# A change to a kernel

A Trainium2 kernel in raw Bass. Each change is traced through the code before it is run; then its result is given, and at the end why.

## The inputs

From the reference program:

~~~python
kernel_name = 'mk_adaln_ffn_d1_seqx_r4_c4f3bc'
~~~

The reference program's inputs, by name, type and shape:

~~~text
x: float32 [8, 256, 512]
cond_2048: float32 [8, 512]
L0_cond_W_ih: float32 [512, 1536]
L0_cond_W_hh: float32 [512, 1536]
L0_cond_b_ih: float32 [1536]
L0_cond_b_hh: float32 [1536]
L0_ffn_w_gate: float32 [512, 8]
L0_ffn_w_gate_up: float32 [8, 512, 512]
L0_ffn_w_down: float32 [8, 256, 512]
L0_ffn_w_sh_gate_up: float32 [512, 2048]
L0_ffn_w_sh_down: float32 [1024, 512]
~~~

## The kernel

This version passes the check below.

~~~python
from contextlib import ExitStack
import numpy as np
import concourse.bass as bass
from concourse import mybir
ALU = mybir.AluOpType
ACT = mybir.ActivationFunctionType
AX = mybir.AxisListType
F32 = mybir.dt.float32
F16 = mybir.dt.float16
U32 = mybir.dt.uint32
U8 = mybir.dt.uint8
P = 128
B, T, D = 8, 256, 512
KC = 4
E = 8
TB = 32
NBLK = T // TB
N = TB * B
SUB = 16
CH = 2048
NCHUNK = 24
A_SH = 2.0 ** -64
A_RT = 2.0 ** -74
CB = 1024.0
QUOTA = 3700.0
QUOTA_F = 3050.0
CATCH_UP = 3600.0
WINDOW_0 = 2500.0
WINDOW = 2000.0
WINDOW_A = 2600.0
EARLY = 9
LOAD_STEPS = 4
X_STEPS = 3
X_STEPS_2 = 2
WINDOW_S = 2900.0
NEV = 4
ARENA = 212832
BLOCKS = [(32 * k, 32) for k in range(8)]
class Flow:
    def __init__(self, nc, ctx):
        self.nc, self.ctx = nc, ctx
        self.q = {k: [] for k in ("pe", "dve", "act", "sp")}
        self.count = {}
        self.sems = {}
    def sem(self, name):
        self.sems[name] = self.ctx.enter_context(self.nc.semaphore(name))
        self.count[name] = 0
        return name
    def op(self, eng, fn, waits=(), post=None, by=1):
        if post is not None:
            self.count[post] += by
        self.q[eng].append((tuple(w for w in waits if w is not None), fn, post, by))
        return (post, self.count[post]) if post is not None else None
    def play(self, eng, e):
        met = {}
        for waits, fn, post, by in self.q[eng]:
            need = {}
            for s, v in waits:
                need[s] = max(need.get(s, 0), v)
            for s, v in need.items():
                if met.get(s, 0) < v:
                    e.wait_ge(self.sems[s], v)
                    met[s] = v
            ins = fn(e)
            if post is not None:
                ins.then_inc(self.sems[post], by)
def adaln_ffn(nc, x, h0, wih, whh, bih, bhh, wr, wgu, wd, ident, iota, y):
    with ExitStack() as ctx:
        f = Flow(nc, ctx)
        def psum(name):
            return ctx.enter_context(nc.psum_tensor(name, [P, 512], F32))
        arena = ctx.enter_context(nc.sbuf_tensor("arena", [P, ARENA], U8))
        gi_d = nc.dram_tensor("gi_scratch", [NBLK, P, 12, N], F32)
        def view(off, n, dt):
            size = 2 if dt == F16 else 4
            return arena[:, off:off + n * size].bitcast(dt)
        psG = psum("psG")
        psM = psum("psM")
        psU = [psum("psU0"), psum("psU1")]
        psD = [psum(f"psD{i}") for i in range(4)]
        SHIFT = 2
        W_HH, W_GU, W_D = 0, 12, 60
        W_IH = 72
        X_MAX = W_GU + SHIFT + 16
        D_MAX = W_GU + SHIFT + 32
        U0 = 87 * CH
        def raw(slot, n):
            return view(slot * CH, n * 512, F32)
        def half(slot, part):
            return view(slot * CH + part * 1024, 512, F16)
        gi_2 = view(U0 + 8192, 3072, F32).rearrange("p (s f n) -> p s f n", s=2, f=12)
        hb = [view(U0 + 4096 * k, 2048, F16).rearrange("p (s c n) -> p s c n", s=2, c=KC) for k in range(2)]
        gi = [view(U0 + 8192 + 6144 * k, 1536, F32).rearrange("p (f n) -> p f n", f=12) for k in range(2)]
        xy = view(U0 + 20480, 1024, F32).rearrange("p (c n) -> p c n", c=KC)
        xp_raw = U0 + 20480
        XS = [U0 + 4096, U0 + 24576]
        ev = [view(o, 256, F32) for o in (71 * CH, 71 * CH + 1024, 86 * CH, 86 * CH + 1024)]
        X = [view(o, 256, F32) for o in (U0 + 24576, U0 + 25600, 86 * CH)]
        AH = [view(o, 512, F16).rearrange("p (s n) -> p s n", s=2) for o in (U0 + 26624, U0 + 27648, 86 * CH + 1024)]
        g0 = U0 + 28672
        Tt = view(g0, 576, F32).rearrange("p (f m) -> p f m", f=12)
        g0 += 2304
        Hs, zh, qq, zc, nc1 = [view(g0 + 128 * k, 32, F32) for k in range(5)]
        h0f = qq
        g0 += 640
        Uv = view(g0, 96, F32)
        g0 += 384
        c0 = g0
        idf = view(c0, 128, F32)
        cT = view(c0, 256, F16)
        idh = view(c0 + 512, 128, F16)
        sc = view(c0 + 768, 32, F32)
        iot = view(c0 + 896, 8, F32)
        bi = view(c0 + 928, 12, F32)
        bh = view(c0 + 976, 12, F32)
        bs = view(c0 + 1024, 12, F32)
        wr_h = view(c0 + 1072, 64, F16).rearrange("p (s n) -> p s n", s=2)
        hst = [view(c0 + 1200 + 256 * k, 128, F16).rearrange("p (c q n) -> p c q n", q=4, c=KC) for k in range(2)]
        mx = view(c0 + 1712, 48, F32)
        gcol = view(c0 + 1904, 16, F32)
        rt = view(c0 + 1968, 128, F32)
        wr_raw = rt[:, 0:32]
        cmb = view(c0 + 2480, 32, F16).rearrange("p (t s e) -> p t s e", t=2, s=2)
        idx = view(c0 + 2544, 16, U32)
        sel = view(c0 + 2608, 8, F16)
        assert c0 + 2624 <= ARENA
        for n_ in ("ld_i", "ld_a", "ld_x0", "ld_x1", "ld_ih0", "ld_ih1", "ld_hh0", "ld_hh1", "ld_e0", "ld_e1", "ld_l0", "ld_l1",
                   *(f"ld_gu{q}" for q in range(6)), *(f"ld_d{q}" for q in range(3)), "ld_gi0",
                   "ld_gi1", "ld_xy", "ld_xp", "st_y", "prep_v", "prep_a", "prep_p", "gi_p", "gi_a",
                   "gru_p", "gru_v", "gru_a", "ffn_p", "ffn_v", "ffn_a"):
            f.sem(n_)
        for k in range(NEV):
            f.sem(f"st_gi{k}")
        def ld(out, in_, post, *waits):
            return f.op("sp", lambda e: e.dma_start(out, in_), waits, post, 16)
        def pv(fn, *waits):
            return f.op("dve", fn, waits, "prep_v")
        def pa(fn, *waits):
            return f.op("act", fn, waits, "prep_a")
        def col(k):
            return sc[:, k:k + 1]
        (PX0, PIH, PHH, PR, PH, PX1, PX, PGU, PD) = range(9)
        SX0, SIH, SHH, SR, SH_, SX1, SX, SGU, SD = range(10, 19)
        (C_SH, C_TR, C_TN, C_GI0, C_GI1, C_GI, C_IR, C_MIR, C_TG, C_OUT, C_T0, C_T1) = range(20, 32)
        def piece(w, dst, first, n, sem, *waits):
            return ld(raw(dst, n), w[:, 512 * first:512 * (first + n)], sem, *waits)
        v_xp, v_xs, v_gi_piece, v_st = {}, {}, {}, {}
        now, at = [-X_STEPS], {}
        def load_xp(p):
            at[("x", p)] = now[0] if p == 1 else now[0] + (X_STEPS if now[0] < 8 else X_STEPS_2)
            v_xp[p] = ld(view(xp_raw, 1024, F32), x[:, 1024 * p:1024 * (p + 1)], "ld_xp", v_xs.get(p - 1))
        v_i = ld(idf, ident, "ld_i")
        load_xp(0)
        v_ihl = [piece(wih, W_IH + SHIFT + 6 * q, 6 * q, 6, f"ld_ih{q}") for q in range(2)]
        v_hhl = [piece(whh, W_HH + SHIFT + 6 * q, 6 * q, 6, f"ld_hh{q}") for q in range(2)]
        for out, src in ((h0f, h0), (wr_raw, wr), (iot, iota), (bi, bih), (bh, bhh)):
            v_a = ld(out, src, "ld_a")
        def rowmax(out, in_, *waits):
            return pv(lambda e: e.tensor_reduce(out, in_, AX.X, ALU.max, apply_absolute_value=True), *waits)
        def rowsum(out, in_, *waits):
            return pa(lambda e: e.activation(in_, in_, ACT.Abs, accum_out=out), *waits)
        def spread(k0, nk, *dep):
            v = f.op("pe", lambda e: e.matmul(psM[0:nk, 0:128], gcol[:, k0:k0 + nk], idf[:, :], start=True, stop=True),
                     (*dep, v_i), "prep_p")
            v = pv(lambda e: e.tensor_reduce(mx[0:nk, 40:41], psM[0:nk, 0:128], AX.X, ALU.max), v)
            v = f.op("pe", lambda e: e.matmul(psM[:, 0:nk], mx[0:nk, 40:41].broadcast_to([nk, 128]), idf[0:nk, 0:nk],
                                              start=True, stop=True), (v,), "prep_p")
            return pv(lambda e: e.tensor_scalar(sc[:, k0:k0 + nk], psM[:, 0:nk], 2.0 ** -40, None, ALU.max), v)
        def floors(k0, nk, v):
            bits = sc[:, k0:k0 + nk].bitcast(U32)
            v = pv(lambda e: e.tensor_scalar(bits, bits, 0x7F800000, None, ALU.bitwise_and), v)
            v = pv(lambda e: e.reciprocal(sc[:, 10 + k0:10 + k0 + nk], sc[:, k0:k0 + nk]), v)
            return pv(lambda e: e.tensor_scalar(sc[:, 10 + k0:10 + k0 + nk], sc[:, 10 + k0:10 + k0 + nk],
                                                2.0 ** 14, None, ALU.mult), v)
        def prod(out, a, b, k, v):
            return pv(lambda e: e.scalar_tensor_tensor(out=col(out), in0=col(a), scalar=k, in1=col(b),
                                                       op0=ALU.mult, op1=ALU.mult), v)
        v_z = [pv(lambda e, k=k: e.memset(hst[k], 0.0)) for k in range(2)][-1]
        v_x0 = rowmax(gcol[:, PX0:PX0 + 1], view(xp_raw, 1024, F32), v_xp[0])
        rowmax(mx[:, 41:42], raw(W_IH + SHIFT, 6), v_ihl[0])
        v_ihm = pa(lambda e: e.activation(raw(W_D + 1, 3), raw(W_IH + SHIFT + 9, 3), ACT.Abs, accum_out=mx[:, 42:43]), v_ihl[1])
        v = rowmax(mx[:, 43:44], raw(W_IH + SHIFT + 6, 3), v_ihl[1])
        v = rowmax(gcol[:, PIH:PIH + 1], mx[:, 41:44], v, v_ihm)
        v = spread(PX0, 2, v)
        v_sc = floors(PX0, 2, v)
        def split(src, hi, lo, scale, *waits):
            v = pa(lambda e: e.activation(hi, src, ACT.Copy, scale=scale), *waits)
            return pv(lambda e: e.scalar_tensor_tensor(out=lo, in0=src, scalar=scale, in1=hi,
                                                       op0=ALU.mult, op1=ALU.subtract), v)
        def split_row(base, n, scale, dep, v):
            old = [v] * SHIFT
            for k in range(n):
                old.append(split(raw(base + SHIFT + k, 1), half(base + k, 0), half(base + k, 1), scale, dep(k), old[k]))
                yield old[-1]
        def x_raw(k):
            return view(xp_raw + CH * k, 512, F32)
        def x_half(p, k, part):
            return view(XS[p % 2] + CH * k + 1024 * part, 512, F16)
        for k in range(2):
            v_xs[0] = split(x_raw(k), x_half(0, k, 0), x_half(0, k, 1), col(SX0), v_xp[0], v_sc)
        load_xp(1)
        v_xl = [piece(x, X_MAX + 6 * q, 4 + 6 * q, 6, f"ld_x{q}") for q in range(2)]
        ih_split = split_row(W_IH, 12, col(SIH), lambda k: v_ihl[k // 6], v_sc)
        v_ihs = {k: next(ih_split) for k in range(8)}
        v_late = [piece(wd, D_MAX + 8 * q, EARLY + 8 * q, (8, 7)[q], f"ld_l{q}") for q in range(2)]
        v_gu = {q: piece(wgu, W_GU + SHIFT + 8 * q, 8 * q, 8, f"ld_gu{q}") for q in range(2)}
        v_t0 = prod(C_T0, PX0, PIH, 2.0 ** -28, v_sc)
        v_bias = {}
        c3 = lambda a: a.rearrange("p (c b) -> p c b", b=B)
        class Splits:
            def __init__(self, n, aps, scale, dep, start, done):
                self.n, self.aps, self.scale, self.dep, self.done = n, aps, scale, dep, done
                self.low = [start] * SHIFT
                self.high = []
            def ahead(self):
                k = len(self.high)
                if k < self.n and k < len(self.low) and self.dep(k) is not None:
                    src, hi, _ = self.aps(k)
                    self.high.append(pa(lambda e: e.activation(hi, src, ACT.Copy, scale=self.scale),
                                        *self.dep(k), self.low[k]))
                    return True
            def follow(self):
                k = len(self.low) - SHIFT
                src, hi, lo = self.aps(k)
                self.low.append(pv(lambda e: e.scalar_tensor_tensor(out=lo, in0=src, scalar=self.scale, in1=hi,
                                                                    op0=ALU.mult, op1=ALU.subtract), self.high[k]))
                self.done(k, self.low[-1])
            def ready(self):
                return len(self.low) - SHIFT < len(self.high)
            def over(self):
                return len(self.low) - SHIFT == self.n
        def in_place(base):
            return lambda k: (raw(base + SHIFT + k, 1), half(base + k, 0), half(base + k, 1))
        PROD = ((0, 0), (0, 1), (1, 0))
        act_now = []
        late_dve = []
        ew = []
        work = []
        act_work = []
        urgent = []
        gi_ps = [psU[0], psU[1], *psD]
        v_ev, v_evs, made = {}, {}, []
        def input_gates(p):
            while p not in v_xs:
                yield None
            for fc in range(12):
                n = 12 * p + fc
                ps = gi_ps[n % 6][:, 0:N]
                while n >= 6 and n - 6 not in v_ev:
                    yield None
                for c in range(KC):
                    for i, (px, pw) in enumerate(PROD):
                        w_ap = half(W_IH + fc // 4 * 4 + c, pw)[:, (fc % 4) * 128:(fc % 4) * 128 + 128]
                        x_ap = x_half(p, c // 2, px)[:, (c % 2) * 256:(c % 2) * 256 + 256]
                        st, sp_ = (c == 0 and i == 0), (c == KC - 1 and i == 2)
                        r = f.op("pe", lambda e, ps=ps, w_ap=w_ap, x_ap=x_ap, st=st, sp_=sp_:
                                 e.matmul(ps, w_ap, x_ap, start=st, stop=sp_),
                                 (v_ihs[fc // 4 * 4 + 3], v_xs[p], v_ev.get(n - 6)) if st else (), "gi_p" if sp_ else None)
                        yield 109.0
                def evacuate(n=n, fc=fc, ps=ps, r=r):
                    if p == 0:
                        o_ap, i_ap, free = gi_2[:, :, fc], ps.rearrange("p (s n) -> p s n", s=2), None
                    else:
                        o_ap, i_ap, free = ev[n % NEV], ps, v_evs.get(n - NEV)
                    cg = col((C_GI0, C_GI1, C_GI)[min(p, 2)])
                    if p == 0 and fc % 2:
                        v_ev[n] = pv(lambda e: e.tensor_scalar(o_ap, i_ap, cg, bs[:, fc:fc + 1], ALU.mult, ALU.add),
                                     r, v_bias[0])
                    else:
                        v_ev[n] = f.op("act", lambda e: e.activation(o_ap, i_ap, ACT.Identity, bias=bs[:, fc:fc + 1],
                                                                     scale=cg), (r, v_bias[min(p, 2)], free), "gi_a")
                    if p:
                        v_evs[n] = ld(gi_d[p, :, fc, :], ev[n % NEV], f"st_gi{n % NEV}", v_ev[n])
                        v_st.setdefault(p, []).append(v_evs[n])
                act_now.append(evacuate)
                made.append(n)
            v_gi_piece[p] = r
            if p + 2 < NBLK:
                split_x(p + 2)
            if p == NBLK - 1:
                while len(v_st.get(p, ())) < 12:
                    yield None
                stored = [w for q in v_st.values() for w in q]
                v_gi_read.extend((v_ev[12 * NBLK - 1], r, *stored[-4:]))
                while not v_gus:
                    yield None
                for q in range(3):
                    at[("d", q)] = now[0] + 2 + q
                    v_d[q] = piece(wd, W_D + SHIFT + EARLY + 5 * q, EARLY + 5 * q, 5, f"ld_d{q}", r, *v_gus, *stored)
                load_xy(0)
        v_d, v_gus, v_gs, v_ds = {}, [], {}, {}
        v_gil, v_xyl, v_xys = {}, {}, {}
        def load_gi(s, free):
            off = (s * SUB * B) % N
            p = (s * SUB * B) // N
            assert len(v_st[p]) == 12
            v_gil[s] = ld(gi[s % 2], gi_d[p, :, :, off:off + SUB * B], f"ld_gi{s % 2}", *v_st[p], free)
        def load_xy(b):
            v_xyl[b] = ld(xy[:, :, 0:BLOCKS[b][1] * B], of_tokens(x, b), "ld_xy", v_xys.get(b - 1, v_xs[NBLK - 1]))
        def of_tokens(a, b):
            t0, nt = BLOCKS[b]
            q, o = t0 // TB, (t0 % TB) * B
            return a[:, 1024 * q:1024 * (q + 1)].rearrange("p (c n) -> p c n", c=KC)[:, :, o:o + nt * B]
        splits = []
        junk = raw(W_GU, 2)
        bounds, v_xsums, v_sums, v_maxs, v_sx = [], [], [], [], []
        v_early = []
        scaled = []
        def split_x(p):
            def done(k, v):
                if k == 1:
                    v_xs[p] = v
                    if p + 1 < NBLK:
                        load_xp(p + 1)
            def dep(k):
                if p in v_xp and (p == 1 or v_sx) and now[0] >= at[("x", p)]:
                    return (v_xp[p], v_s2) if p == 1 else (v_xp[p], v_sx[0], v_gi_piece[p - 2])
            splits.insert(0, Splits(2, lambda k: (x_raw(k), x_half(p, k, 0), x_half(p, k, 1)), col(SX1 if p == 1 else SX),
                                    dep, None, done))
        def sum_x(k):
            v_xsums.append(pa(lambda e: e.activation(raw(X_MAX + 2 * k, 2), raw(X_MAX + 2 * k, 2), ACT.Abs,
                                                     accum_out=gcol[:, 10 + k:11 + k]), v_xl[k // 3]))
            if k == 5:
                stages(PX, (gcol[:, 10:16],), then_x, 0)
        def then_x(v):
            v_sx.append(v)
            v = prod(C_T0, PX, PIH, 2.0 ** -28, v)
            v_bias[2] = prod(C_GI, C_T0, C_SH, 1.0, v)
        def bound(k, of, *waits):
            v_sums.append(pa(lambda e: e.activation(junk[:, 0:of.shape[-1]], of, ACT.Abs, accum_out=mx[:, k:k + 1]),
                             v_sums[-1] if v_sums else None, *waits))
            bounded(k)
        def bounded(k):
            bounds.append(k)
            if len(bounds) == 37:
                scales()
        def stages(k0, cols, then, place):
            got, nk = {}, len(cols)
            def s1():
                for k, c in enumerate(cols):
                    v = rowmax(gcol[:, k0 + k:k0 + k + 1], c, *(q[-1] for q in (v_xsums, v_sums, v_maxs) if q))
                got["p"] = f.op("pe", lambda e: e.matmul(psM[0:nk, 0:128], gcol[:, k0:k0 + nk], idf[:, :],
                                                         start=True, stop=True), (v, v_i), "prep_p")
            def s2():
                v = pv(lambda e: e.tensor_reduce(mx[0:nk, 40:41], psM[0:nk, 0:128], AX.X, ALU.max), got["p"])
                got["p"] = f.op("pe", lambda e: e.matmul(psM[:, 0:nk], mx[0:nk, 40:41].broadcast_to([nk, 128]),
                                                         idf[0:nk, 0:nk], start=True, stop=True), (v,), "prep_p")
            def s3():
                v = pv(lambda e: e.tensor_scalar(sc[:, k0:k0 + nk], psM[:, 0:nk], 2.0 ** -40, None, ALU.max), got["p"])
                then(floors(k0, nk, v))
            work[place:place] = [(300, s1), (300, s2), (1200, s3)]
        def scales():
            def done(k, v):
                if k % 4 == 3:
                    v_gs[k // 4] = v
                if k == 47:
                    v_gus.append(v)
            def then(v0):
                v = prod(C_TG, PGU, PH, 2.0 ** -29, v0)
                splits.append(Splits(48, in_place(W_GU), col(SGU), lambda k: (v_gu[k // 8],), v, done))
                v = prod(C_T0, PGU, PH, 2.0 ** 3, v0)
                v = prod(C_T1, C_T0, C_T0, 1.0, v)
                v = prod(C_OUT, PD, C_T1, 2.0 ** -13, v)
                scaled.append(v)
                splits.append(Splits(24, in_place(W_D), col(SD), of_d, v, v_ds.__setitem__))
            def of_d(k):
                if v_gus and (k < EARLY or v_d and now[0] >= at[("d", (k - EARLY) // 5)]):
                    return v_gus[0], v_early[k // 5] if k < EARLY else v_d[(k - EARLY) // 5]
            stages(PGU, (mx[:, 0:24], mx[:, 24:37]), then, len(work))
        gv = lambda fn, *w: f.op("dve", fn, w, "gru_v")
        ga = lambda fn, *w: f.op("act", fn, w, "gru_a")
        whv = [[view((W_HH + c * 3) * CH, 3 * 1024, F16)
                .rearrange("p (g s c k) -> p g s c k", g=3, s=2, c=KC)[:, :, part] for part in range(2)]
               for c in range(KC)]
        v_hb_free = {}
        block_of = [b for b, (t0, n) in enumerate(BLOCKS) for _ in range(n)]
        Tin = Tt.rearrange("p f (i m) -> p f m i", i=3)
        U3 = c3(Uv)
        Ur, Uz, Un = Uv[:, 0:32], Uv[:, 32:64], Uv[:, 64:96]
        def gt_of(t):
            return gi[t // SUB % 2][:, :, (t % SUB) * B:(t % SUB) * B + B]
        def place_gates(t, *waits):
            return ga(lambda e: e.activation(Tt[:, 0:8, 32:40], gt_of(t)[:, 0:8], ACT.Copy), v_gil[t // SUB], *waits)
        def step_pe(t):
            prev = hst[(t + 1) % 2]
            first = True
            for c in range(KC):
                for part in range(2):
                    for j in range(4):
                        w_ap = whv[c][part][:, :, :, 32 * j:32 * j + 32]
                        l_ap = prev[:, c].rearrange("p q n -> p (q n)")
                        o_ap = psG[32 * j:32 * j + 32, 0:384]
                        fin = c == KC - 1 and part == 1 and j == 3
                        r = f.op("pe", lambda e, o_ap=o_ap, l_ap=l_ap, w_ap=w_ap, c=c, part=part, j=j:
                                 e.matmul(o_ap, l_ap, w_ap, start=(c == 0 and part == 0), stop=(c == KC - 1 and part == 1),
                                          tile_position=(0, 32 * j)),
                                 (state["lo"], v_hhs[0]) if first else (), "gru_p" if fin else None)
                        first = False
            return r
        def step(t, v_mm):
            b = block_of[t]
            tl = t - BLOCKS[b][0]
            s = t // SUB
            gt = gt_of(t)
            new = hst[t % 2]
            t_r = gv(lambda e: e.transpose(Tt[:, 0:4, 0:32], psG[:, 0:128].rearrange("p (f m) -> p f m", m=32)), v_mm)
            t_zn = gv(lambda e: e.transpose(Tt[:, 4:12, 0:32], psG[:, 128:384].rearrange("p (f m) -> p f m", m=32)),
                      state["placed"])
            r_r = gv(lambda e: e.tensor_reduce(U3[:, 0:4], Tin[:, 0:4, 0:B], AX.X, ALU.add), t_r)
            s_r = ga(lambda e: e.activation(Ur, Ur, ACT.Tanh, scale=col(C_TR)), r_r)
            r_zn = gv(lambda e: e.tensor_reduce(U3[:, 4:12], Tin[:, 4:12, 0:B], AX.X, ALU.add), t_zn)
            s_z = ga(lambda e: e.activation(Uz, Uz, ACT.Tanh, scale=col(C_TR)), r_zn)
            q_ = gv(lambda e: e.scalar_tensor_tensor(out=qq, in0=Ur, scalar=1.0, in1=Un, op0=ALU.add, op1=ALU.mult),
                    s_r, r_zn)
            w_ = gv(lambda e: e.scalar_tensor_tensor(out=c3(qq), in0=c3(qq), scalar=0.5, in1=gt[:, 8:12, :],
                                                     op0=ALU.mult, op1=ALU.add), q_)
            s_n = ga(lambda e: e.activation(qq, qq, ACT.Tanh, scale=col(C_TN)), w_)
            zc_ = gv(lambda e: e.scalar_tensor_tensor(out=zc, in0=Uz, scalar=-1.0, in1=nc1, op0=ALU.add, op1=ALU.mult),
                     s_z)
            zh_ = gv(lambda e: e.scalar_tensor_tensor(out=zh, in0=Uz, scalar=1.0, in1=Hs, op0=ALU.add, op1=ALU.mult),
                     state["H"])
            m_ = gv(lambda e: e.tensor_tensor(zc, zc, qq, ALU.mult), s_n, zc_)
            if t + 1 < T:
                state["placed"] = place_gates(t + 1)
            while act_now:
                act_now.pop(0)()
            h_ = gv(lambda e: e.scalar_tensor_tensor(out=Hs, in0=zh, scalar=0.5, in1=zc, op0=ALU.mult, op1=ALU.add), m_)
            hi_ = gv(lambda e: e.scalar_tensor_tensor(out=new[:, :, 0], in0=c3(zh), scalar=0.5, in1=c3(zc),
                                                      op0=ALU.mult, op1=ALU.add))
            lo_ = gv(lambda e: e.tensor_tensor(new[:, :, 2], c3(Hs), new[:, :, 0], ALU.subtract), hi_)
            state["H"], state["lo"] = h_, lo_
            dst = hb[b % 2][:, :, :, tl * B:tl * B + B].rearrange("p s c n -> p c s n")
            src = new.rearrange("p c (s z) n -> p c s z n", s=2)[:, :, :, 0]
            free = v_gi_piece[NBLK - 2] if b == 1 else v_hb_free.get(b - 2)
            state["kept"] = ga(lambda e: e.activation(dst, src, ACT.Copy), lo_, free)
            if (t + 1) % SUB == 0 and s + 2 < T // SUB:
                load_gi(s + 2, w_)
        v_u_free = [None, None]
        v_x_free = [None] * 3
        v_ah_free = [None] * 3
        v_cb_free = [None]
        v_cmb_free = [None]
        v_d_free = [None] * 4
        turn = [0]
        current_nt = [N]
        gone = [0]
        finished = [-1]
        downs = [0]
        begun = set()
        def fv(fn, *w):
            return f.op("dve", fn, w, "ffn_v")
        def fa(fn, *w):
            return f.op("act", fn, w, "ffn_a")
        def ffn(b, v_h):
            t0, nt = BLOCKS[b][0], BLOCKS[b][1] * B
            ntc = nt // 128
            hh = hb[b % 2]
            current_nt[0] = nt
            def mm_(out, l_ap, r_ap, st, sp_, waits, post):
                return f.op("pe", lambda e: e.matmul(out, l_ap, r_ap, start=st, stop=sp_), waits,
                            "ffn_p" if post else None)
            route = {}
            lg = psM[:, 0:8 * ntc]
            m8, pr, p8, t1, t2 = (rt[:, 16 * k:16 * k + 8 * ntc] for k in range(5))
            fi, w2, sm = rt[:, 80:80 + 8 * ntc], rt[:, 96:96 + 8 * ntc], rt[:, 112:128]
            pair = lambda a: a.rearrange("p (t e) -> p t e", e=E)
            ix = idx[:, 0:8 * ntc]
            TC = (slice(0, 8), slice(8, 16))[:ntc]
            def router_1():
                for o in TC:
                    v = fv(lambda e, o=o: e.max(m8[:, o], lg[:, o]), route["l"])
                v = fv(lambda e: e.tensor_scalar(sm[:, 0:ntc], pair(m8)[:, :, 0], col(C_MIR), None, ALU.mult), v)
                for k, o in enumerate(TC):
                    a = fa(lambda e, k=k, o=o: e.activation(pr[:, o], lg[:, o], ACT.Exp, bias=sm[:, k:k + 1],
                                                            scale=col(C_IR), accum_out=sm[:, 2 + k:3 + k]), v)
                route["a"] = a
            def router_2():
                v = fv(lambda e: e.reciprocal(sm[:, 4:4 + ntc], sm[:, 2:2 + ntc]), route["a"])
                for k, o in enumerate(TC):
                    v = fv(lambda e, k=k, o=o: e.tensor_scalar(pr[:, o], pr[:, o], sm[:, 4 + k:5 + k], None, ALU.mult), v)
                for o in TC:
                    vm = fv(lambda e, o=o: e.max(p8[:, o], pr[:, o]), v)
                for o in TC:
                    vi = fv(lambda e, o=o: e.max_index(ix[:, o], p8[:, o], pr[:, o]), vm)
                route["s"] = fv(lambda e: e.tensor_tensor(sm[:, 6:6 + ntc], pair(p8)[:, :, 0], pair(p8)[:, :, 1], ALU.add), vm)
                route["i"] = fv(lambda e: e.tensor_copy(fi, ix), vi)
            def router_3():
                v = fv(lambda e: e.reciprocal(sm[:, 8:8 + ntc], sm[:, 6:6 + ntc]), route["s"])
                for k, o in enumerate(TC):
                    vt = fv(lambda e, k=k, o=o: e.tensor_scalar(t1[:, o], iot, fi[:, 8 * k:8 * k + 1], None, ALU.is_equal),
                            route["i"])
                for k, o in enumerate(TC):
                    vp = fv(lambda e, k=k, o=o: e.tensor_scalar(pr[:, o], pr[:, o], sm[:, 8 + k:9 + k], CB,
                                                                ALU.mult, ALU.mult), v)
                for k, o in enumerate(TC):
                    v = fv(lambda e, k=k, o=o: e.scalar_tensor_tensor(
                        out=t2[:, o], in0=iot, scalar=fi[:, 8 * k + 1:8 * k + 2], in1=t1[:, o],
                        op0=ALU.is_equal, op1=ALU.add), vt, vp)
                v = fv(lambda e: e.tensor_tensor(w2, pr, t2, ALU.mult), v)
                v = fv(lambda e: e.tensor_copy(cmb[:, 0:ntc, 0], pair(w2)), v, v_cmb_free[0])
                route["v"] = fv(lambda e: e.tensor_tensor(cmb[:, 0:ntc, 1], pair(w2), cmb[:, 0:ntc, 0], ALU.subtract), v)
            def logits():
                for tc in range(ntc):
                    for c in range(KC):
                        for i, (ph, pw) in enumerate(PROD):
                            st, sp_ = (c == 0 and i == 0), (c == KC - 1 and i == 2)
                            route["l"] = mm_(psM[:, tc * 8:tc * 8 + 8], hh[:, ph, c, tc * 128:tc * 128 + 128],
                                       wr_h[:, pw, c * 8:c * 8 + 8], st, sp_,
                                       (v_h, v_cb_free[0], v_small, ("prep_v", f.count["prep_v"])) if st else (), sp_)
                            yield 40.0
                for r_ in (router_1, router_2, router_3):
                    work.append((1000, r_))
            order = list(range(16, 24)) + list(range(16))
            done = {}
            def unit_ct():
                for tc in range(ntc):
                    r = mm_(psM[0:16, 128 * tc:128 * tc + 128], cmb[:, tc].rearrange("p s e -> p (s e)"), idh, True, True,
                            (route["v"], v_cb_free[0]), tc == ntc - 1)
                    yield 60.0
                v_cmb_free[0] = r
                def keep():
                    route["t"] = fa(lambda e: e.activation(cT[0:16, 0:nt], psM[0:16, 0:nt], ACT.Copy), r)
                act_now.append(keep)
            def unit_cb(i):
                while "t" not in route:
                    yield None
                e_ = i // 2
                route[e_] = mm_(psM[:, 0:nt], sel[0:16, e_:e_ + 1].broadcast_to([16, 128]), cT[0:16, 0:nt], True, True,
                                (route["t"], v_cb_free[0]), True)
                yield nt / 2.4 + 2.5
            def unit_gu(n_, i):
                k = turn[0] % 2
                while turn[0] - 2 >= gone[0]:
                    yield None
                if i < 16:
                    cols = ((4 + i // 2, (i % 2) * 128), (4 + i // 2, 256 + (i % 2) * 128))
                else:
                    s = i - 16
                    cols = ((2 * (s // 4), (s % 4) * 128), (2 * (s // 4) + 1, (s % 4) * 128))
                for gu, (e_, o) in enumerate(cols):
                    while e_ not in v_gs:
                        yield None
                    for c in range(KC):
                        for j, (ph, pw) in enumerate(PROD):
                            st, sp_ = (c == 0 and j == 0), (c == KC - 1 and j == 2)
                            w_ap = half(W_GU + e_ * 4 + c, pw)[:, o:o + 128]
                            r = mm_(psU[k][:, 256 * gu:256 * gu + nt], w_ap, hh[:, ph, c, 0:nt], st, sp_,
                                    (v_h, v_u_free[k], v_gs[e_], *v_gi_read) if st else (), sp_ and gu == 1)
                            yield nt / 2.4 + 2.5
                return r
            def elementwise(n_, i, r):
                k, x_ = turn[0] % 2, turn[0] % 3
                turn[0] += 1
                t_, a_ = X[x_][:, 0:nt], AH[x_][:, :, 0:nt]
                g, u = psU[k][:, 0:nt], psU[k][:, 256:256 + nt]
                got = {}
                def gate():
                    got["a"] = fa(lambda e: e.activation(t_, g, ACT.Tanh, scale=col(C_TG)), r, v_x_free[x_], *v_gi_read)
                def up():
                    if "a" not in got:
                        gate()
                        act_now.remove(gate)
                    v = fv(lambda e: e.scalar_tensor_tensor(out=t_, in0=t_, scalar=1.0, in1=g,
                                                            op0=ALU.add, op1=ALU.mult), got["a"])
                    if late_dve:
                        late_dve.pop(0)()
                    al = A_RT if i < 16 else A_SH
                    v = fv(lambda e: e.scalar_tensor_tensor(out=t_, in0=t_, scalar=al, in1=u,
                                                            op0=ALU.mult, op1=ALU.mult), v)
                    v_u_free[k] = v
                    gone[0] += 1
                    if i < 16:
                        v = fv(lambda e: e.tensor_tensor(t_, t_, psM[:, 0:nt], ALU.mult), v, route[i // 2])
                        v_cb_free[0] = v
                    got["hi"] = fa(lambda e: e.activation(a_[:, 0], t_, ACT.Copy), v, v_ah_free[x_])
                    late_dve.append(low)
                def low():
                    v = fv(lambda e: e.tensor_tensor(a_[:, 1], t_, a_[:, 0], ALU.subtract), got["hi"])
                    v_x_free[x_] = v
                    done[n_] = (v, x_)
                act_now.append(gate)
                ew.append((1700 if nt == N else 1000, up))
            def unit_down(n_, i):
                while n_ not in done or (n_, i) and (i - 16) % 24 not in v_ds:
                    yield None
                v, k = done[n_]
                d_ = (i - 16) % 24
                for hc in range(4):
                    for j, (pa_, pw) in enumerate(PROD):
                        st, sp_ = (n_ == 0 and j == 0), (n_ == 23 and j == 2)
                        w_ap = half(W_D + d_, pw)[:, hc * 128:hc * 128 + 128]
                        r = mm_(psD[hc][:, 0:nt], w_ap, AH[k][:, pa_, 0:nt], st, sp_,
                                (v, v_ds[d_], v_d_free[hc]) if j == 0 else (), hc == 3 and j == 2)
                        yield nt / 2.4 + 2.5
                v_ah_free[k] = r
                downs[0] += 1
                if n_ == 23:
                    def finish(hc):
                        v = fv(lambda e: e.scalar_tensor_tensor(
                            out=xy[:, hc, 0:nt], in0=psD[hc][:, 0:nt], scalar=col(C_OUT), in1=xy[:, hc, 0:nt],
                            op0=ALU.mult, op1=ALU.add), r, v_xyl[b])
                        v_d_free[hc] = v
                        if hc == 3:
                            v_xys[b] = ld(of_tokens(y, b), xy[:, :, 0:nt], "st_y", v)
                            if b + 1 < len(BLOCKS):
                                load_xy(b + 1)
                            finished[0] = b
                    urgent.extend((350, lambda hc=hc: finish(hc)) for hc in range(4))
            started = turn[0]
            while b == 0 and not v_gi_read:
                yield None
            begun.add(b)
            for n_, i in enumerate(order):
                if n_ == 1:
                    while gone[0] < started or not scaled:
                        yield None
                    yield from logits()
                if n_ > 3 and "v" in route and "c" not in route:
                    route["c"] = True
                    yield from unit_ct()
                r = yield from unit_gu(n_, i)
                if n_ == 23:
                    v_hb_free[b] = r
                while downs[0] < turn[0] - 2:
                    yield None
                if i >= 16:
                    elementwise(n_, i, r)
                if n_ > 1:
                    while finished[0] != b - 1:
                        yield None
                    yield from unit_down(n_ - 2, order[n_ - 2])
                if i < 16:
                    if i % 2 == 0:
                        while "c" not in route and "v" not in route:
                            yield None
                        if "c" not in route:
                            route["c"] = True
                            yield from unit_ct()
                        while (n_ - 1 not in done and not late_ok(n_ - 1)):
                            yield None
                        yield from unit_cb(i)
                    elementwise(n_, i, r)
            yield from unit_down(22, order[22])
            yield from unit_down(23, order[23])
        def late_ok(n_):
            return not ew
        def do_work(budget, a_budget=WINDOW_A):
            def spend(queue, n):
                left = budget
                while queue and left > 0 and n > 0:
                    c, fn = queue.pop(0)
                    fn()
                    left -= c
                    n -= 1
                    if fn.__name__ in ("s1", "s2"):
                        break
                return left
            budget = spend(urgent, 4)
            if not ew and late_dve:
                late_dve.pop(0)()
                budget -= 500
            budget = spend(ew, 1)
            for q in splits:
                while q.ready() and budget > 0:
                    q.follow()
                    q.ahead()
                    budget -= 700
                    a_budget -= 560
            splits[:] = [q for q in splits if not q.over()]
            budget = spend(work, 9)
            spend(ew, 1)
            for q in splits:
                while q.ahead():
                    a_budget -= 560
            while act_work and a_budget > 0:
                c, fn = act_work.pop(0)
                fn()
                a_budget -= c
        blocks = []
        def fill(budget):
            while budget > 0:
                for g in blocks[:2]:
                    c = next(g, "end")
                    if c == "end":
                        blocks.remove(g)
                        break
                    if c is not None:
                        budget -= c
                        break
                else:
                    return
        v_gi_read = []
        x_sums, v_hhs = [], []
        gates_0 = input_gates(0)
        def next_gates(k):
            for _ in gates_0:
                if len(made) > k:
                    break
        for k in range(4):
            next_gates(k)
        rowmax(gcol[:, PR:PR + 1], wr_raw, v_a)
        rowmax(gcol[:, PH:PH + 1], h0f, v_a)
        v = rowmax(mx[:, 44:45], raw(W_HH + SHIFT, 3), v_hhl[0])
        v_hm = pa(lambda e: e.activation(raw(W_D + 1, 9), raw(W_HH + SHIFT + 3, 9), ACT.Abs, accum_out=mx[:, 45:46]),
                  *v_hhl, v_ihm)
        v = rowmax(gcol[:, PHH:PHH + 1], mx[:, 44:46], v, v_hm)
        v = rowmax(gcol[:, PX1:PX1 + 1], view(xp_raw, 1024, F32), v_xp[1])
        v = spread(PHH, 4, v)
        v = pv(lambda e: e.tensor_scalar(col(PH), col(PH), 1.0, None, ALU.max), v)
        v_s2 = v = floors(PHH, 4, v)
        v_cs = prod(C_SH, SHH, SH_, 1.0, v)
        v_tn = prod(C_TN, PHH, PH, 2.0 ** -28, v)
        v = pv(lambda e: e.tensor_tensor(bs[:, 0:8], bi[:, 0:8], bh[:, 0:8], ALU.add), v_a)
        v = pv(lambda e: e.tensor_copy(bs[:, 8:12], bi[:, 8:12]), v_a)
        v = pv(lambda e: e.tensor_scalar(bs, bs, col(C_SH), None, ALU.mult), v_cs, v)
        v_bias[0] = prod(C_GI0, C_T0, C_SH, 1.0, v_cs)
        h03 = c3(h0f)
        v = pv(lambda e: e.tensor_scalar(hst[1][:, :, 0], h03, col(SH_), None, ALU.mult), v_s2, v_z)
        vh = pv(lambda e: e.tensor_scalar(Hs, h0f, col(SH_), None, ALU.mult), v_s2)
        vn = pv(lambda e: e.memset(nc1, -0.5))
        v_h0 = pv(lambda e: e.tensor_tensor(hst[1][:, :, 2], c3(Hs), hst[1][:, :, 0], ALU.subtract), v, vh)
        pv(lambda e: e.tensor_scalar(bh, bh, col(C_SH), None, ALU.mult), v_cs)
        pv(lambda e: e.tensor_scalar(nc1, nc1, col(SH_), None, ALU.mult), vn)
        v_tr = pv(lambda e: e.tensor_scalar(col(C_TR), col(C_TN), 0.5, None, ALU.mult), v_tn)
        v_bn = pv(lambda e: e.tensor_copy(Tt[:, 8:12, 32:40],
                                          bh[:, 8:12].rearrange("p (c o) -> p c o", o=1).broadcast_to([P, KC, B])), v_tr)
        state = {"lo": v_h0, "H": v_bn, "zh": None}
        for k in range(8, 12):
            v_ihs[k] = next(ih_split)
        hh_split = split_row(W_HH, 12, col(SHH), lambda k: v_hhl[k // 6], v_s2)
        for k in range(12):
            act_now.pop(0)()
            if k < 8:
                next_gates(k + 4)
            v_hh_k = next(hh_split)
        v_hhs.append(v_hh_k)
        for _ in gates_0:
            pass
        v = prod(C_T0, PX1, PIH, 2.0 ** -28, v_bias[0])
        v_bias[1] = prod(C_GI1, C_T0, C_SH, 1.0, v)
        split_x(1)
        prod(C_IR, PR, PH, 2.0 ** -28, v_s2)
        prod(C_MIR, PR, PH, -(2.0 ** -28), v_s2)
        v = pv(lambda e: e.tensor_scalar(wr_h[:, 0], wr_raw, col(SR), None, ALU.mult), v_s2)
        pv(lambda e: e.tensor_copy(idh, idf), v_i)
        pv(lambda e: e.tensor_tensor(sel[0:16], idf[0:16, 0:8], idf[0:16, 8:16], ALU.add), v_i)
        v_small = pv(lambda e: e.scalar_tensor_tensor(out=wr_h[:, 1], in0=wr_raw, scalar=col(SR), in1=wr_h[:, 0],
                                                      op0=ALU.mult, op1=ALU.subtract), v)
        v_gil[0] = v_gil[1] = v_ev[10]
        state["placed"] = place_gates(0, v_ev[11])
        def bound_late(k):
            bound(24 + k, raw(D_MAX + 2 * k, 2 if k < 7 else 1), v_late[2 * k // 8])
        def bound_gu(k):
            bound(k, raw(W_GU + SHIFT + 2 * k, 2), v_gu[k // 4])
        def bound_early(k):
            bound(32 + k, raw(W_D + SHIFT + 2 * k, 2 if k < 4 else 1), v_early[2 * k // 5],
                  v_early[min(2 * k + 1, EARLY - 1) // 5])
        def max_gu(k):
            v_maxs.append(rowmax(mx[:, k:k + 1], raw(W_GU + SHIFT + 2 * k, 2), v_gu[k // 4]))
            bounded(k)
        def load_gu(q):
            v_gu[q] = piece(wgu, W_GU + SHIFT + 8 * q, 8 * q, 8, f"ld_gu{q}", (v_xsums if q < 4 else v_sums)[-1])
        def load_early(q):
            v_early.append(piece(wd, W_D + SHIFT + 5 * q, 5 * q, (5, 4)[q], f"ld_e{q}", v_hm))
        loads = [(load_gu, 2), (load_gu, 3), (load_early, 0), (load_early, 1)]
        due = []
        def late_bounded():
            loads[0:0] = [(load_gu, 4), (load_gu, 5)]
        def follow_load(fn, q, t):
            if fn is load_gu:
                due.append((t, work, [(1150, lambda k=k: max_gu(k)) for k in range(4 * q, 4 * q + 4)]))
            elif q:
                due.append((t, act_work, [(950, lambda k=k: bound_early(k)) for k in range(5)]))
        def next_load(t):
            if loads and len(v_xsums) == 6:
                fn, q = loads.pop(0)
                fn(q)
                follow_load(fn, q, t + LOAD_STEPS)
            while due and due[0][0] <= t:
                due[0][1].extend(due[0][2])
                due.pop(0)
        for k in range(6):
            act_work.append((950, lambda k=k: sum_x(k)))
        for k in range(8):
            act_work.append((950, lambda k=k: bound_late(k)))
        act_work.append((0, late_bounded))
        for q in range(2):
            follow_load(load_gu, q, 1 + q)
        do_work(0.0)
        do_work(1400.0, 0.0)
        blocks += [input_gates(p) for p in range(1, NBLK)]
        for t in range(T):
            b = block_of[t]
            now[0] = t
            while t == BLOCKS[b][0] and b >= 2 and b - 2 not in v_hb_free:
                fill(2700.0)
                while act_now:
                    act_now.pop(0)()
                do_work(2500.0)
            v_mm = step_pe(t)
            while t == BLOCKS[1][0] and NBLK - 2 not in v_gi_piece:
                fill(2700.0)
                while act_now:
                    act_now.pop(0)()
                do_work(2500.0)
            fill(QUOTA if t < TB else (CATCH_UP if b - 1 not in begun else QUOTA_F))
            step(t, v_mm)
            next_load(t)
            do_work(WINDOW_0 if t < TB else (WINDOW_S if splits else WINDOW))
            if t + 1 == BLOCKS[b][0] + BLOCKS[b][1]:
                blocks.append(ffn(b, state["kept"]))
        now[0] = 2 * T
        while blocks or urgent or work or ew or late_dve or splits:
            fill(2700.0)
            while act_now:
                act_now.pop(0)()
            do_work(2500.0)
        block = ctx.enter_context(nc.Block())
        @block.sync
        def _(e):
            f.play("sp", e)
            for s in ("st_y", *(f"st_gi{k}" for k in range(NEV))):
                e.wait_ge(f.sems[s], f.count[s])
        @block.tensor
        def _(e):
            f.play("pe", e)
        @block.vector
        def _(e):
            f.play("dve", e)
        @block.scalar
        def _(e):
            f.play("act", e)
def kernel(x, cond_2048, L0_cond_W_ih, L0_cond_W_hh, L0_cond_b_ih, L0_cond_b_hh, L0_ffn_w_gate,
           L0_ffn_w_gate_up, L0_ffn_w_down, L0_ffn_w_sh_gate_up, L0_ffn_w_sh_down):
    import concourse.bacc as _bacc
    from concourse.bass_utils import run_bass_kernel_spmd as _run
    c = np.ascontiguousarray
    def rows(w):
        k, m = w.shape
        return np.asarray(w).reshape(k // 128, 128, m).transpose(1, 0, 2)
    arrays = {
        "x": c(np.asarray(x).transpose(2, 1, 0).reshape(4, 128, 8, 256).transpose(1, 2, 0, 3).reshape(128, 8192)),
        "h0": c(rows(np.asarray(cond_2048).T).reshape(128, 32)),
        "wih": c(rows(L0_cond_W_ih).reshape(128, 4, 3, 512).transpose(0, 2, 1, 3).reshape(128, 6144)),
        "whh": c(rows(L0_cond_W_hh).reshape(128, 6144)),
        "bih": c(np.asarray(L0_cond_b_ih).reshape(12, 128).T),
        "bhh": c(np.asarray(L0_cond_b_hh).reshape(12, 128).T),
        "wr": c(rows(L0_ffn_w_gate).reshape(128, 32)),
        "wgu": c(np.concatenate([rows(L0_ffn_w_sh_gate_up).reshape(128, 4, 4, 512)[:, :, [0, 2, 1, 3]].transpose(0, 2, 1, 3),
                                 np.asarray(L0_ffn_w_gate_up).reshape(8, 4, 128, 512).transpose(2, 0, 1, 3)],
                                axis=1).reshape(128, 24576)),
        "wd": c(np.concatenate([rows(L0_ffn_w_sh_down), rows(np.asarray(L0_ffn_w_down).reshape(2048, 512))],
                               axis=1).reshape(128, 12288)),
        "ident": np.eye(128, dtype=np.float32),
        "iota": c(np.broadcast_to(np.arange(8, dtype=np.float32), (128, 8))),
    }
    nc = _bacc.Bacc("TRN2", target_bir_lowering=False, num_devices=1)
    args = [nc.dram_tensor(n, a.shape, mybir.dt.from_np(a.dtype), kind="ExternalInput").ap()
            for n, a in arrays.items()]
    out = nc.dram_tensor("y", (128, 8192), F32, kind="ExternalOutput").ap()
    adaln_ffn(nc, *args, out)
    r = _run(nc, [arrays], core_ids=[0])
    got = r.results[0]["y"]
    return c(got.reshape(128, 8, 4, 32, 8).transpose(4, 1, 3, 2, 0).reshape(8, 256, 512))
~~~

## The check

Each version is built for the chip and then run in the instruction-level simulator with its race detector on. The run must end, and the outputs must be finite and agree with the reference within bounds. A version can fail by a data race, a semaphore race, a deadlock, NaN or inf, wrong values, a read of memory that it has not written, or a refusal by the build. The simulator fills memory that was never written with NaN and refuses most reads of bytes that still belong to an earlier tile.

## Change 1, to the kernel above

~~~diff
--- before.py
+++ after.py
@@ -23,9 +23,9 @@
 A_RT = 2.0 ** -74
 CB = 1024.0
 QUOTA = 3700.0
-QUOTA_F = 3050.0
+QUOTA_F = 2980.0
 CATCH_UP = 3600.0
-WINDOW_0 = 2500.0
+WINDOW_0 = 2800.0
 WINDOW = 2000.0
 WINDOW_A = 2600.0
 EARLY = 9
@@ -704,6 +704,8 @@
         v_hm = pa(lambda e: e.activation(raw(W_D + 1, 9), raw(W_HH + SHIFT + 3, 9), ACT.Abs, accum_out=mx[:, 45:46]),
                   *v_hhl, v_ihm)
         v = rowmax(gcol[:, PHH:PHH + 1], mx[:, 44:46], v, v_hm)
+        for k in range(3):
+            sum_x(k)
         v = rowmax(gcol[:, PX1:PX1 + 1], view(xp_raw, 1024, F32), v_xp[1])
         v = spread(PHH, 4, v)
         v = pv(lambda e: e.tensor_scalar(col(PH), col(PH), 1.0, None, ALU.max), v)
@@ -779,15 +781,15 @@
             while due and due[0][0] <= t:
                 due[0][1].extend(due[0][2])
                 due.pop(0)
-        for k in range(6):
-            act_work.append((950, lambda k=k: sum_x(k)))
+        for k in range(3, 6):
+            sum_x(k)
         for k in range(8):
             act_work.append((950, lambda k=k: bound_late(k)))
         act_work.append((0, late_bounded))
         for q in range(2):
             follow_load(load_gu, q, 1 + q)
         do_work(0.0)
-        do_work(1400.0, 0.0)
+        do_work(1500.0, 0.0)
         blocks += [input_gates(p) for p in range(1, NBLK)]
         for t in range(T):
             b = block_of[t]
~~~

### Trace

1. Hunks in order.
- `QUOTA_F` 2980, `WINDOW_0` 2800: budgets of `fill` and `do_work`; they shift where queued work is emitted.
- `sum_x(0..2)` emitted in the prologue: ScalarE Abs in place on `raw(X_MAX + 2k, 2)`, `accum_out=gcol[:, 10+k]`, posts `prep_a`, waits `v_xl[0]`.
- `sum_x(3..5)` called directly instead of through `act_work`; k=5 calls `stages(PX, ...)`, which puts s1, s2, s3 at the head of `work` (`psM`, `mx[:, 40]`, `gcol[:, PX]`, `sc`).
- `do_work(1500.0, 0.0)` instead of 1400.

2. Bytes of `sum_x`. `X_MAX` = 30, so slots 30..41, loaded by `v_xl` (6 slots each). k=0..2 covers 30..35 with `v_xl[0]`; k=3..5 covers 36..41 with `v_xl[1]`. `gcol[:, 10:16]` is disjoint from columns 0..5 used by `spread`. The inserted activations sit after `v_hm` on ScalarE and need only a DMA. `v = rowmax(...PHH...)` is unaffected, and `prep_a` values are computed at trace time. Closed by `v_xl[k // 3]`.

3. First `do_work(0.0)`. Budget 0, so `spend(work, 9)` runs nothing. `ahead()` of `split_x(1)`: `at[("x",1)]` = -3 = `now[0]`, so two hi Copies go to ScalarE, `a_budget` 2600-1120 = 1480. Then `act_work` now starts with `bound_late(0)` (530 left) and `bound_late(1)`. Before, these were `sum_x(0)`, `sum_x(1)`.

4. `bound`. It writes `junk = raw(W_GU, 2)`, slots 12..13, reads slots 46.. under `v_late`, and chains on `v_sums[-1]`. Who else uses slots 12..13? `whh` loads at `W_HH + SHIFT` = 2..13, so the last two raw whh slots are `junk`. Readers: `v_hm` (ScalarE, slots 5..13) and `split_row` k=10, 11, whose hi Copy is on ScalarE and whose lo `scalar_tensor_tensor` on VectorE reads `raw(12,1)`, `raw(13,1)`.

5. Does `bound_late(0)` follow VectorE's read of slot 13 (`v_hh_k`, k=11)? Its own waits are only `v_late[0]`. Order must come from an earlier ScalarE wait whose chain reaches that read. ScalarE after the k=11 hi Copy (which waits `old[11]`, the lo of k=9):
- `place_gates(0, v_ev[11])`: `v_ev[11]` is the VectorE evacuation emitted at the top of trip k=11, before the lo of k=11 and after the lo of k=10. It covers slot 12 by count, not slot 13.
- `sum_x(3..5)`: `ld_x1` only.
- hi Copies of piece 1: `v_xp[1]`, `v_s2`, `low[k]` = None; all older.
So no ScalarE wait reaches the lo of k=11. `junk[:, 0:1024]` spans slot 13: a ScalarE write against an unordered VectorE read.

6. How was this closed before? After the prologue, `act_work` held `sum_x(2..5)` first. Step 0: `do_work` runs sum_x 2, 3, 4 (2600 budget), after `step(0)`. There `s_r` on ScalarE waits `gru_v` for `r_r`, a VectorE instruction issued after the lo of k=11 and behind PE's wait on `v_hhs[0]` through `v_mm`. All `bound_late` calls then followed that chain. The change moves two of them ahead of `step(0)`, losing it.

7. Real timing. Between lie several long ScalarE activations, so the lo probably finishes first and the values survive; the missing edge remains on every schedule.

8. `stages(PX)` early. `do_work(1500.0, 0.0)`: both `follow` calls leave 100, so s1 runs. Its rowmax waits `v_xsums[-1]` and `v_sums[-1]`. The matmul into `psM` waits that VectorE op, which lies after the last `psM` read of `spread(PHH)`. s2, s3 follow at steps 0 and 1, with the break after s1 and s2. `C_T0` is rewritten in `then_x` long after `v_bias[1]` read it.

9. `load_gu(2)` now at t=0: slots 30..37, waits `v_xsums[-1]`, the last ScalarE access to 30..41. `load_gu(4)`, `(5)` wait `v_sums[-1]`, appended after all eight `bound_late` by `late_bounded`. `load_early` writes 62..70 after `v_hm`. Those hold.

10. Budgets. The generators guard their dependencies with `yield None` and tokens; a new race from the shifted interleave was not traced in full. It would come later than step 5.

11. Weighing. The write of `junk` over slot 13 by `bound_late(0)`, unordered against the VectorE split read of the last whh slot, arises in the prologue and is certain to lack an edge. The race detector should report it first; wrong values are only possible.

Verdict before the run: it fails with a data race (chance of passing: 10 in 100).

### Result

The version failed with a data race.

~~~text
RaceCondition: Single-core race (core 0)
WRITE(arena) without proper synchronization with prior op READ(arena) which is DVE instruction #69, but this WRITE is only synchronized with DVE instructions through #68.
Prior Instruction I-17765 : DVE TensorScalarPtr wait:S[prep_a]>=31 out=[dt.float16@arena_set+11776:[[106416, 128], [1, 512]]] in=[dt.float32@arena_set+6656:[[53208, 128], [1, 512]], dt.float32@arena_set+52748:[[53208, 128], [1, 1]], dt.float16@arena_set+11264:[[106416, 128], [1, 512]]] op0=AluOpType.mult reverse0=False op1=AluOpType.subtract reverse1=False apply_transpose=False is_tensor_scalar_addr=False is_scalar_tensor_tensor=True is_tensor_tensor_scan=False negate_second_output=False  update:S[prep_v]++1
Current Instruction I-25902 : ACT Activation wait:S[ld_l0]>=16 out=[dt.float32@arena_set+6144:[[53208, 128], [1, 1024]], dt.float32@arena_set+52996:[[53208, 128], [1, 1]]] in=[dt.float32@arena_set+23552:[[53208, 128], [1, 1024]], 0, 1, 0] func=ActivationFunctionType.Abs  update:S[prep_a]++1
~~~

## Trying a fix

Step 5 found this. DVE #69 reads `raw(13, 1)`, float32 offset 6656, and writes `half(11, 1)`; the Activation is `bound_late(0)` writing `junk` from 6144, waiting only on `ld_l0`. Its ordering stops at #68. `bound_late` needs the token in `v_hhs`.

~~~diff
--- before.py
+++ after.py
@@ -752,5 +752,5 @@
         state["placed"] = place_gates(0, v_ev[11])
         def bound_late(k):
-            bound(24 + k, raw(D_MAX + 2 * k, 2 if k < 7 else 1), v_late[2 * k // 8])
+            bound(24 + k, raw(D_MAX + 2 * k, 2 if k < 7 else 1), v_late[2 * k // 8], *v_hhs)
         def bound_gu(k):
             bound(k, raw(W_GU + SHIFT + 2 * k, 2), v_gu[k // 4])
~~~

The first `junk` write now waits for the k=11 split, and later `bound` calls chain on `v_sums`. No cycle arises: that VectorE split needs only an earlier ScalarE copy. The early `stages(PX)` and the loads keep their tokens. The remaining risk is a fault hidden behind this one, from the new budgets shifting the later interleave, but the generators carry guards and tokens for that. Chance of passing: 87 in 100.

The patched version passed the check.

The pass confirms that the missing edge was the only fault the check found, with `QUOTA_F` 2980, `WINDOW_0` 2800 and the moved `sum_x` calls all kept; no hunk was tested alone, and the patched version was not run on a chip. The token cures the race. Only the first `bound_late` needs it, since later `bound` calls chain on `v_sums`; the repeated token adds no wait in `play`. Nothing of the change is given up.

## Why change 1 failed

A write needs a semaphore chain to an earlier read of the same bytes by another engine. The Trainium skill, page "Trainium Architecture — The Big Picture", says that engines synchronize only through semaphores and that unsynced access is a real hazard. Before the change, every `bound` followed `s_r` of `step(0)`, whose chain reached that read.

On a chip an early write would corrupt the low half split from that `whh` slot; the long activations between make it unlikely (not run).

The trace in hindsight. Step 5 decided it: "no ScalarE wait reaches the lo of k=11" is what the message reports. Steps 3 and 6 hold: the budget left after the two hi Copies lets two `act_work` items run.

Step 10 did not trace the shifted budgets in full. The patched version keeps all three of them (`QUOTA_F`, `WINDOW_0` and the 1500 of `do_work`) and the moved calls, so its pass showed no fault from them, nor from what steps 8 and 9 cover.

To carry over. When a change alters a budgeted work queue or its budgets, recompute which items now run in each `do_work` call, and check that the reads and writes of each moved item still have a semaphore chain from every earlier conflicting access on another engine and, for ScalarE and VectorE, on the same engine. Here that was the scratch write of `junk` after the VectorE read of a `whh` slot.
